# A change to a kernel

A Trainium2 kernel in Tile. Each change is traced through the code before it is run; then its result is given, and at the end why.

## The inputs

From the reference program:

~~~python
kernel_name = 'mk_adj_resnorm_d2_adj_512_afa544'
def setup_inputs(seed: int = 0):
    np.random.seed(seed)
    _w = jnp.asarray
    def _rec_inputs():
        import jax
        import jax.numpy as jnp
        _gk = jax.random.key(seed)
        x = -0.0002928 + 1 * jax.random.normal(jax.random.fold_in(_gk, 1), (64, 256, 512), jnp.float32)
        _a = jax.random.bernoulli(jax.random.fold_in(_gk, 2), 0.125, (256, 256))
        _af = _a.astype(jnp.float32)
        adj = _af
        return x, adj
    x, adj = _rec_inputs()
    def _L0_gnn_setup():
        import jax, jax.numpy as jnp
        import numpy as np
        B, N, D, H = (4, 2048, 512, 8)
        HD = D // H
        key = jax.random.key(seed)
        ks = jax.random.split(key, 10)
        x = jax.random.normal(ks[0], (B, N, D), dtype=jnp.float32)
        adj = (jax.random.uniform(ks[1], (N, N)) < 0.1).astype(jnp.float32)
        s = 1.0 / np.sqrt(D)
        Wq = jax.random.normal(ks[2], (D, D), dtype=jnp.float32) * s
        Wk = jax.random.normal(ks[3], (D, D), dtype=jnp.float32) * s
        Wv = jax.random.normal(ks[4], (D, D), dtype=jnp.float32) * s
        Wo = jax.random.normal(ks[5], (D, D), dtype=jnp.float32) * s
        bq = jnp.zeros((D,), jnp.float32)
        bk = jnp.zeros((D,), jnp.float32)
        bv = jnp.zeros((D,), jnp.float32)
        bo = jnp.zeros((D,), jnp.float32)
        return {'x': x, 'adj': adj, 'Wq': Wq, 'bq': bq, 'Wk': Wk, 'bk': bk, 'Wv': Wv, 'bv': bv, 'Wo': Wo, 'bo': bo}
    _L0_gnn_all = _L0_gnn_setup()
    _L0_gnn_in = {k: v for k, v in _L0_gnn_all.items() if k in ('Wq', 'bq', 'Wk', 'bk', 'Wv', 'bv', 'Wo', 'bo', )}
    del _L0_gnn_all
    def _L1_gnn_setup():
        import jax, jax.numpy as jnp
        import numpy as np
        B, N, D, O = (8, 4096, 512, 512)
        key = jax.random.key(seed)
        k1, k2, k3, k4 = jax.random.split(key, 4)
        x = jax.random.normal(k1, (B, N, D), dtype=jnp.float32)
        adj = jax.random.uniform(k2, (N, N), dtype=jnp.float32)
        weight = jax.random.normal(k3, (D, O), dtype=jnp.float32) * 0.02
        bias = jax.random.normal(k4, (O,), dtype=jnp.float32) * 0.02
        return {'x': x, 'adj': adj, 'weight': weight, 'bias': bias}
    _L1_gnn_all = _L1_gnn_setup()
    _L1_gnn_in = {k: v for k, v in _L1_gnn_all.items() if k in ('weight', 'bias', )}
    del _L1_gnn_all
    return {
        "x": x,
        "adj": adj,
        "L0_gnn_Wq": _L0_gnn_in["Wq"],
        "L0_gnn_bq": _L0_gnn_in["bq"],
        "L0_gnn_Wk": _L0_gnn_in["Wk"],
        "L0_gnn_bk": _L0_gnn_in["bk"],
        "L0_gnn_Wv": _L0_gnn_in["Wv"],
        "L0_gnn_bv": _L0_gnn_in["bv"],
        "L0_gnn_Wo": _L0_gnn_in["Wo"],
        "L0_gnn_bo": _L0_gnn_in["bo"],
        "L1_gnn_weight": _L1_gnn_in["weight"],
        "L1_gnn_bias": _L1_gnn_in["bias"],
    }
~~~

## The kernel

This version passes the check below.

~~~python
import math
from contextlib import ExitStack
import concourse.bass as bass
import concourse.tile as tile
from concourse import mybir
from concourse.masks import make_identity
F32 = mybir.dt.float32
F32R = mybir.dt.float32r
I32 = mybir.dt.int32
AF = mybir.ActivationFunctionType
OP = mybir.AluOpType
AX = mybir.AxisListType
P = 128
H = 8
EPS = 1e-5
FINE = 4096.0
MASKED = -1000000000.0
RANGE = 1e15
def tile_adj_resnorm(tc, x, adj, wq, bq, wk, bk, wv, bv, wo, bo, w1, b1, out):
    good = fast(tc, x, adj, wq, bq, wk, bk, wv, bv, wo, bo, w1, b1, out)
    with tc.If(good < P):
        general(tc, x, adj, wq, bq, wk, bk, wv, bv, wo, bo, w1, b1, out)
def fast(tc, x, adj, wq, bq, wk, bk, wv, bv, wo, bo, w1, b1, out):
    nc = tc.nc
    B, N, D = x.shape
    HD = D // H
    DC = D // P
    NC = N // P
    NP = B // 2
    HF = D // 2
    assert B % 2 == 0 and B > 2 and D == 512 and N == 256 and HD == 64
    qscale = 1.0 / math.sqrt(HD)
    xc = x.rearrange("(t b) (c p) d -> t b c p d", b=2, p=P)
    xb = x.rearrange("(t b) (m i) (d q j) -> t d q i (b m) j", b=2, i=32, d=DC, q=4)
    xr = x.rearrange("(t b) (c p) d -> t p b c d", b=2, p=P)
    outr = out.rearrange("(t b) (c p) d -> t b p c d", b=2, p=P)
    ctx = ExitStack()
    pool = lambda name, bufs, **kw: ctx.enter_context(tc.tile_pool(name=name, bufs=bufs, **kw))
    cpool = pool("consts", 1)
    xpool = pool("xp", 1)
    stage = pool("stage", 4)
    parts = pool("parts", 4)
    chunks = pool("chunks", 3)
    differences = pool("differences", 4)
    wring = pool("wr", 6)
    scratch = pool("scratch", 1, space=bass.MemoryType.DRAM)
    rpool = pool("rp", 2)
    one = pool("one", 1)
    qk = pool("qk", 3)
    four = pool("four", 4)
    small = pool("small", 2)
    ps_at = pool("ps_at", 4, space=bass.MemoryType.PSUM)
    ps_mm = pool("ps_mm", 4, space=bass.MemoryType.PSUM)
    XC, R, XF, XG, XL, XD, Q, K, V, E, SM, O, HL, Y, ST, CP, CUT = ({} for _ in range(17))
    def load_x(p, i):
        if p < NP:
            t = XC[p, i] = stage.tile([P, D], F32, name="x")
            for q in range(4):
                nc.sync.dma_start(t[q * 32:(q + 1) * 32].rearrange("i (m j) -> i m j", j=32), xb[p, i, q])
    def load_r(p):
        if p < NP:
            t = rpool.tile([P, 2, NC, D], F32, name="r")
            nc.sync.dma_start(t, xr[p])
            R[p] = [t[:, b] for b in range(2)]
    ones = cpool.tile([P, 32], F32, name="ones")
    nc.gpsimd.memset(ones, 1.0)
    for i in range(4):
        t = XC[0, i] = four.tile([P, D], F32, name="v")
        nc.sync.dma_start(t, xc[0, i // 2, i % 2])
    ident = one.tile([P, P], F32, name="zc")
    make_identity(nc, ident)
    def by_partition(b, name):
        t = cpool.tile([P, DC], F32, name=name)
        nc.sync.dma_start(t, b.rearrange("(c p) -> p c", p=P))
        return t
    def on_all(b, name):
        t = cpool.tile([P, D], F32, name=name)
        nc.sync.dma_start(t, b.partition_broadcast(P))
        return t
    SOURCE = dict(v=wv, q=wq, k=wk, o=wo, l=w1)
    WP, SCRATCH, RAW = {}, {}, {}
    STREAM = [(name, p, i) for w in range(1, NP - 1) for name, p in
              (("o", w - 1), ("v", w + 1), ("q", w + 1), ("k", w + 1),
               *([("l", w - 1)] if w < NP - 2 else [("o", w), ("l", w - 1)])) for i in range(3)]
    def load_w(n=1):
        for _ in range(n):
            if STREAM:
                name, p, i = STREAM.pop(0)
                t = wring.tile([P, DC, D], F32R, name="wr")
                nc.gpsimd.dma_start(t, SCRATCH[name, i])
                WP[name, p, i] = t
    def raw_weight(name, tiles, queue):
        for i in range(3):
            SCRATCH[name, i] = scratch.tile([P, DC, D], F32, name=f"{name}{i}")
        n = DC // len(tiles)
        for i, t in enumerate(tiles):
            for k in range(n):
                RAW[name, i * n + k] = t[:, k]
            w = SOURCE[name][i * n * P:(i + 1) * n * P]
            if name == "o":
                for a in range(n):
                    queue.dma_start(t[:, a], w.rearrange("(h a i) e -> a h i e", h=4, a=2)[a])
            else:
                queue.dma_start(t, w.rearrange("(c p) e -> p c e", p=P))
    def split_w(name, k):
        high, low, diff = (parts.tile([P, D], F32R, name=n) for n in ("high", "low", "diff"))
        cut = one.tile([P, D], F32, name="cut")
        cut_low(RAW[name, k], cut, low)
        difference(RAW[name, k], low, diff)
        nc.scalar.activation(high, cut, AF.Copy)
        nc.scalar.activation(low, low.bitcast(F32), AF.Copy, scale=FINE)
        nc.scalar.activation(diff, diff.bitcast(F32), AF.Copy, scale=-1 / FINE)
        for i, part in enumerate((high, low, diff)):
            nc.sync.dma_start(SCRATCH[name, i][:, k], part.bitcast(F32))
    LOADS = [(1 + n // 4, n % 4) for n in range(4 * NP - 4)]
    def load_next():
        if LOADS:
            load_x(*LOADS.pop(0))
    def cut_low(a, cut, low):
        nc.vector.tensor_scalar(cut.bitcast(I32), a.bitcast(I32), -int(FINE), None, op0=OP.bitwise_and)
        nc.vector.tensor_tensor(low, a, cut, op=OP.subtract)
    def difference(a, low, diff):
        nc.vector.scalar_tensor_tensor(diff, low.bitcast(F32), -(FINE + 1), a, op0=OP.mult, op1=OP.add)
    raw_weight("v", [four.tile([P, 2, D], F32, name="o") for _ in range(2)], nc.scalar)
    nc.scalar.activation(small.tile([P, 1], F32, name="table"), ones[:, 0:1], AF.Exp)
    whole = lambda: [rpool.tile([P, DC, D], F32, name="r")]
    raw_weight("q", whole(), nc.sync)
    bq_s, bk_s = by_partition(bq, "bq"), by_partition(bk, "bk")
    raw_weight("k", whole(), nc.sync)
    adj_s = one.tile([P, NC, N], F32, name="sm")
    nc.sync.dma_start(adj_s, adj.rearrange("(c p) m -> p c m", p=P))
    for _ in range(4):
        load_next()
    bv_s = cpool.tile([P, DC], F32, name="bv")
    for d in range(DC):
        nc.sync.dma_start(bv_s[:, d:d + 1], bv.rearrange("(g h a i u) -> g a h i u", h=4, a=2, i=32, u=1)[d // 2, d % 2])
    bo_s, b1_s = on_all(bo, "bo"), on_all(b1, "b1")
    power = cpool.tile([P, 4], F32, name="power")
    nc.gpsimd.memset(power, -0.5)
    adjT = cpool.tile([P, NC, N], F32R, name="adjT")
    mask = adjT.bitcast(F32)
    acc = cpool.tile([P, N // 32], F32, name="acc")
    def adj_t():
        pt = ps_mm.tile([P, NC, N], F32, name="mm")
        for mc in range(NC):
            for c in range(NC):
                nc.tensor.transpose(pt[:, mc, c * P:(c + 1) * P], adj_s[:, c, mc * P:(mc + 1) * P], ident)
        nc.vector.tensor_copy(adjT, pt)
        square = one.tile([P, NC, N], F32, name="vc")
        nc.vector.tensor_tensor(square, adj_s, adj_s, op=OP.mult)
        nc.vector.tensor_tensor(square, square, adj_s, op=OP.not_equal)
        nc.vector.memset(acc, 0.0)
        nc.vector.tensor_reduce(acc[:, 0:1], square, AX.XY, OP.max)
        nc.vector.tensor_scalar(acc, acc, RANGE * RANGE, None, op0=OP.mult)
    def bv_wo():
        wide = one.tile([P, DC, P], F32, name="vc")
        nc.vector.tensor_copy(wide, bv_s[:, :, None].to_broadcast([P, DC, P]))
        pm = ps_mm.tile([P, D], F32, name="mm")
        for d in range(DC):
            nc.tensor.matmul(pm, wide[:, d, :], RAW["o", d], start=d == 0, stop=d == DC - 1)
        nc.vector.tensor_tensor(bo_s, bo_s, pm, op=OP.add)
    due = []
    def later(n, f, *args):
        due.append([n, f, args])
    def tick():
        for d in due:
            d[0] -= 1
        ready = [d for d in due if d[0] <= 0]
        due[:] = [d for d in due if d[0] > 0]
        for _, f, args in ready:
            f(*args)
    BANKS = {}
    def x_t(p, i):
        xs = XC.pop((p, i))
        if p == 0:
            pt = ps_mm.tile([P, DC, P], F32, name="mm")
            if i == 0:
                for d in range(DC):
                    if d % 2 == 0:
                        t = qk.tile([P, 2, D], F32, name="kT")
                    XF[p, d] = t[:, d % 2]
            for d in range(DC):
                nc.tensor.transpose(pt[:, d, :], xs[:, d * P:(d + 1) * P], ident)
            for d in range(DC):
                to = XF[p, d][:, i * P:(i + 1) * P]
                if d % 2:
                    nc.scalar.activation(to, pt[:, d], AF.Copy)
                else:
                    nc.vector.tensor_copy(to, pt[:, d])
        else:
            if p > 1:
                XF[p, i] = xpool.tile([P, D], F32, name="xT")
                XC[p, i] = xs
            elif i % 2 == 0:
                t = four.tile([P, 2, D], F32, name="o")
                XF[p, i], XF[p, i + 1] = t[:, 0], t[:, 1]
            nc.vector.transpose(XF[p, i], xs)
            if p == 1:
                load_next()
    def x_parts(p, k):
        XG[p, k], XL[p, k] = (parts.tile([P, D], F32R, name=n) for n in ("high", "low"))
        cut_low(XF[p, k], XC[p, k], XL[p, k])
        later(1, x_high, p, k)
    def x_diff(p, k):
        XD[p, k] = parts.tile([P, D], F32R, name="diff")
        difference(XF.pop((p, k)), XL[p, k], XD[p, k])
    def x_high(p, k):
        nc.scalar.activation(XG[p, k], XC.pop((p, k)), AF.Copy)
        load_next()
    def chunk_parts(name, p, j):
        a = (O if name == "o" else Y)[p, j // 2][:, j % 2].rearrange("p k i -> p (k i)")
        cut = one.tile([P, D], F32, name="cut")
        high, low = (chunks.tile([P, D], F32R, name=n) for n in ("chigh", "clow"))
        diff = differences.tile([P, D], F32R, name="cdiff")
        cut_low(a, cut, low)
        difference(a, low, diff)
        CP[name, p, j] = high, low, diff
        CUT[name, p, j] = cut
        later(1, chunk_high, name, p, j)
    def chunk_high(*chunk):
        if chunk in CUT:
            nc.scalar.activation(CP[chunk][0], CUT.pop(chunk), AF.Copy)
    def operands(name, p, j, i, k):
        if (name, p, i) in WP:
            w = WP[name, p, i][:, k]
            rows = CP[name, p, j][i][:, k * P:(k + 1) * P] if name in "ol" else (XG, XL, XD)[i][p, k]
        else:
            w, rows = RAW[name, k], XF[p, k]
        if name in "vqk":
            return (rows[:, j * P:(j + 1) * P], w) if name == "v" else (w[:, j * P:(j + 1) * P], rows)
        return rows, w
    def part_product(pm, name, p, j, i):
        begins = (name, p, 1) in WP
        for k in range(DC):
            nc.tensor.matmul(pm, *operands(name, p, j, i, k), start=k == 0 and i == begins, stop=k == DC - 1,
                             skip_group_check=True)
    def near(name, p, j):
        chunk_high(name, p, j)
        pm = BANKS[name, p, j] = ps_mm.tile([P, D], F32, name="mm")
        if (name, p, 1) in WP:
            part_product(pm, name, p, j, 1)
        part_product(pm, name, p, j, 0)
        if (name, p, 1) in WP:
            nc.scalar.activation(pm, pm, AF.Copy, scale=1 + 1 / FINE)
    def far(name, p, j):
        pm = BANKS.pop((name, p, j))
        if (name, p, 2) in WP:
            part_product(pm, name, p, j, 2)
        b, c = divmod(j, 2)
        if name in "ol":
            r = R[p][b][:, c]
            if p < NP - 2:
                if j == 0:
                    ST[p, name] = small.tile([P, 4], F32, name="sums")
                nc.vector.scalar_tensor_tensor(r, pm, 1.0, r, op0=OP.mult, op1=OP.add, accum_out=ST[p, name][:, j:j + 1])
                if j == 3:
                    norm(p, name)
            else:
                nc.vector.tensor_tensor(r, r, pm, op=OP.add)
                norm_tile(p, name, j)
        elif name == "v":
            if c == 0:
                V[p, b] = four.tile([P, NC, D], F32, name="v")
            nc.scalar.activation(V[p, b][:, c], pm, AF.Copy)
        else:
            T, bias = (K, bk_s) if name == "k" else (Q, bq_s)
            if c == 0:
                T[p, b] = qk.tile([P, 2, 2, N], F32, name=name + "T")
            nc.scalar.activation(T[p, b][:, c].rearrange("p b i -> p (b i)"), pm, AF.Identity, bias=bias[:, j:j + 1])
    UNITS = [(g, b) for g in range(2) for b in range(2)]
    def scores(p, u):
        g, b = UNITS[u]
        for kc in range(NC):
            sc = [ps_at.tile([P, 2, N], F32, name="at") for s in range(2)]
            for a in range(2):
                for s in range(2):
                    r = slice(s * HD, (s + 1) * HD)
                    nc.tensor.matmul(sc[s][:, a, :], K[p, g][r, a, b, kc * P:(kc + 1) * P], Q[p, g][r, a, b, :],
                                     start=True, stop=True)
            e = E[p, u, kc] = one.tile([P, 2, 2, N], F32, name=f"e{kc}")
            for s in range(2):
                nc.scalar.activation(e[:, s], sc[s], AF.Exp, scale=qscale)
            later(1 + kc, masked, p, u, kc)
    def masked(p, u, kc):
        e = E[p, u, kc].rearrange("p s a n -> p (s a) n")
        nc.vector.tensor_tensor(e, e, mask[:, kc:kc + 1, :].to_broadcast([P, 4, N]), op=OP.mult)
        if kc:
            later(1, summed, p, u)
    def summed(p, u):
        sm = SM[p, u] = one.tile([P, 2, 2, N], F32, name="sm")
        nc.vector.tensor_tensor(sm, E[p, u, 0], E[p, u, 1], op=OP.add)
    def values(p, u):
        g, b = UNITS[u]
        if g == 0:
            O[p, b] = four.tile([P, NC, DC, P], F32, name="o")
        while (p, u) not in SM:
            tick()
        e = [E.pop((p, u, kc)) for kc in range(NC)]
        sm = SM.pop((p, u))
        at = ps_at.tile([P, 2, N], F32, name="at")
        for h in range(4):
            nc.tensor.matmul(at[h * 32:(h + 1) * 32, 0, :], ones, sm[:, h % 2, h // 2, :], start=True, stop=True)
        zc = one.tile([P, N], F32, name="zc")
        nc.scalar.activation(zc, at[:, 0, :], AF.Copy)
        at = ps_at.tile([P, 2, N], F32, name="at")
        for a in range(2):
            for kc in range(NC):
                for h in range(4):
                    col = g * HF + h * HD + a * 32
                    nc.tensor.matmul(at[h * 32:(h + 1) * 32, a, :], V[p, b][:, kc, col:col + 32],
                                     e[kc][:, h % 2, h // 2, :], start=kc == 0, stop=kc == NC - 1)
        vc = one.tile([P, 2, N], F32, name="vc")
        nc.scalar.activation(vc, at, AF.Copy)
        divided(p, u, vc, zc)
    def divided(p, u, vc, zc):
        g, b = UNITS[u]
        z = one.tile([P, N], F32, name="z")
        nc.vector.transpose(z, zc)
        z1 = z.rearrange("p (j k) -> p j k", k=32)[:, :, 0]
        rz = small.tile([P, N // 32], F32, name="rz")
        nc.vector.reciprocal(rz, z1)
        rs = one.tile([P, N], F32, name="zc")
        nc.vector.transpose(rs, rz[:, :, None].to_broadcast([P, N // 32, 32]))
        nc.vector.tensor_tensor(O[p, b][:, :, 2 * g:2 * g + 2].rearrange("p c a i -> p a c i"),
                                vc.rearrange("p a (c i) -> p a c i", c=NC),
                                rs.rearrange("p (c i) -> p c i", c=NC)[:, None].to_broadcast([P, 2, NC, P]), op=OP.mult)
        seen = small.tile([P, N // 32], F32, name="seen")
        nc.gpsimd.tensor_tensor(seen, rz, z1, op=OP.add)
        nc.gpsimd.tensor_tensor(acc, acc, seen, op=OP.add)
    def biased(p, b, bias):
        nc.vector.tensor_tensor(R[p][b], R[p][b], bias[:, None, :].to_broadcast([P, NC, D]), op=OP.add)
    def with_bo(p, b):
        biased(p, b, bo_s)
    def norm(p, name):
        mean = small.tile([P, 4], F32, name="mean")
        nc.vector.tensor_scalar(mean, ST.pop((p, name)), -1 / D, None, op0=OP.mult)
        squares = small.tile([P, 4], F32, name="squares")
        for j in range(4):
            later(1 + j // 2, squared, p, j, mean, squares)
        later(2, inverse_roots, p, name, mean, squares)
    def squared(p, j, mean, squares):
        waste = one.tile([P, D], mybir.dt.bfloat16, name="z")
        nc.scalar.activation(waste, R[p][j // 2][:, j % 2], AF.Square, bias=mean[:, j:j + 1], accum_out=squares[:, j:j + 1])
    def inverse_roots(p, name, mean, squares):
        nc.vector.tensor_scalar(squares, squares, 1 / D, EPS, op0=OP.mult, op1=OP.add)
        rstd = small.tile([P, 4], F32, name="rstd")
        nc.gpsimd.tensor_tensor(rstd, squares, power, op=OP.pow)
        later(1, less_of, p, name, 0, mean, rstd)
    def norm_tile(p, name, j):
        st = small.tile([P, nc.vector.BN_STATS_DIM], F32, name="st")
        nc.vector.bn_stats(st, R[p][j // 2][:, j % 2])
        mv = small.tile([P, nc.vector.BN_AGGR_DIM], F32, name="mv")
        nc.vector.bn_aggr(mv, st)
        ve = small.tile([P, 1], F32, name="ve")
        nc.vector.tensor_scalar(ve, mv[:, 1:2], EPS, None, op0=OP.add)
        rstd = small.tile([P, 1], F32, name="rstd1")
        nc.gpsimd.tensor_tensor(rstd, ve, power[:, 0:1], op=OP.pow)
        mean = small.tile([P, 1], F32, name="mean1")
        nc.vector.tensor_scalar(mean, mv[:, 0:1], -1.0, None, op0=OP.mult)
        later(1, less_of, p, name, j, mean, rstd)
    def less_of(p, name, j, mean, rstd):
        n = rstd.shape[1]
        less = small.tile([P, n], F32, name=f"less{n}")
        nc.vector.tensor_tensor(less, mean, rstd, op=OP.mult)
        for i in range(n):
            later(1 + i // 2, normed, p, name == "l", j + i, rstd[:, i:i + 1], less[:, i:i + 1])
    def normed(p, layer, j, rstd, less):
        b, c = divmod(j, 2)
        r = R[p][b][:, c]
        nc.scalar.activation(r, r, AF.Identity, scale=rstd, bias=less)
        if layer and p >= NP - 2:
            nc.sync.dma_start(outr[p, b, :, c], r)
        elif layer and c:
            nc.sync.dma_start(outr[p, b], R[p][b])
        if layer and j == 3:
            R.pop(p)
            if p + 2 < NP - 1:
                load_r(p + 2)
        if layer == 0 and c and (b == 0 or p >= NP - 2):
            for half in range(2):
                later(1 + half, halves, p, b, half)
    def halves(p, b, half):
        if p < NP - 2 or b == 0:
            hl = one.tile([P, 2, NC, HF], F32R, name=f"hl{half}")
        else:
            hl = qk.tile([P, 2, NC, HF], F32R, name=("qT", "kT")[half])
        HL[p, b, half] = hl
        r = R[p][b][:, :, half * HF:(half + 1) * HF]
        nc.scalar.activation(hl[:, 0], r, AF.Copy)
        nc.vector.tensor_tensor(hl[:, 1], r, hl[:, 0].bitcast(F32), op=OP.subtract)
    def adj_x(p, i):
        b, half = divmod(i, 2)
        if half == 0:
            Y[p, b] = four.tile([P, NC, DC, P], F32, name="o")
        while (p, b, half) not in HL:
            tick()
        hl = HL.pop((p, b, half))
        pm = ps_mm.tile([P, 2, N], F32, name="mm")
        for j in range(2):
            for mc in range(NC):
                for i in range(2):
                    nc.tensor.matmul(pm[:, j, :], hl[:, i, mc, j * P:(j + 1) * P], adjT[:, mc, :],
                                     start=mc == 0 and i == 0, stop=mc == NC - 1 and i == 1)
        nc.scalar.activation(Y[p, b][:, :, 2 * half:2 * half + 2].rearrange("p c j i -> p j c i"), pm.rearrange("p j (c i) -> p j c i", c=NC), AF.Copy)
        if half:
            later(1, biased, p, b, b1_s)
        if p < NP - 2 and b == 0:
            later(1, halves, p, 1, half)
    LAGGED = []
    def caught_up(n=0):
        while len(LAGGED) > n:
            name, p, j = LAGGED.pop(0)
            far(name, p, j)
            if j == 3 and (name, p, 2) in WP:
                load_w()
    def block(name, p, j):
        near(name, p, j)
        if j == 3 and (name, p, 0) in WP:
            load_w(2)
        LAGGED.append((name, p, j))
        caught_up(2 if (name, p, 0) in WP else 0)
    def between(w):
        ahead, behind = w + 1, w - 1
        b = lambda name: [(block, name, behind if name in "ol" else ahead, j) for j in range(4)]
        v, q, k, o, l = (b(n) for n in "vqkol")
        c = lambda name, p: [(chunk_parts, name, p, j) for j in range(4)]
        y = [(adj_x, behind, i) for i in range(4)]
        bo_steps = [(with_bo, w, b) for b in range(2)]
        x_steps = [(x_t, w + 2, i) for i in range(4) if w + 2 < NP]
        x1 = [[s for f in (x_t, x_parts) for s in [(f, w + 2, i)] if w + 2 < NP] for i in range(4)]
        x2 = [[(x_diff, w + 2, i)] if w + 2 < NP else [] for i in range(4)]
        slot, f1 = [None], [(caught_up, 1)]
        f0 = [(caught_up,)]
        split = lambda name: [(split_w, name, i) for i in range(4)]
        mixed = lambda m, n: [s for pair in zip(m, n) for s in pair]
        halves_tiles = lambda: [one.tile([P, 2, D], F32, name=f"hl{i}") for i in range(2)]
        if w == -1:
            return [(x_t, 0, i) for i in range(4)] + mixed(v, split("v")) + mixed(q, split("q")) + [(adj_t,)] + \
                mixed(k, x_steps)
        if w == 0:
            raw_weight("o", halves_tiles(), nc.sync)
            PENDING[:] = [s for m, n in zip(x1, x2) for s in m + n]
            return slot + mixed(v, split("k")) + slot + q[:3] + split("o") + [(bv_wo,), (load_w, 3)] + \
                [(lambda: raw_weight("l", halves_tiles(), nc.sync),)] + slot + q[3:] + k[:2] + split("l") + \
                [(load_r, 0)] + slot + k[2:] + bo_steps + c("o", w)[:2] + \
                [(load_w, 3), (load_r, 1)]
        co, cl = c("o", behind), c("l", behind)
        seq = slot + co[2:3] + o[:1] + f1 + co[3:] + o[1:2] + PENDING[:6] + o[2:] + PENDING[6:] + f1 + slot + f0 + v + q[:1] + slot + q[1:2] + f1 + \
            y[:1] + f0 + y[1:2] + q[2:3] + (cl[:2] if w < NP - 2 else []) + y[2:3] + f0 + y[3:] + q[3:] + \
            (cl[2:3] if w < NP - 2 else []) + k[:1] + bo_steps + slot + k[1:2]
        PENDING[:] = x1[3] + x2[3]
        if w == NP - 2:
            co = c("o", w)
            return seq + k[2:3] + co[:1] + k[3:] + co[1:2] + [(block, "o", w, 0)] + cl[:1] + [(block, "o", w, 1)] + cl[1:2]
        seq += k[2:] + x1[0] + l[:1] + f1 + x2[0] + x1[1] + x2[1] + l[1:2] + cl[3:] + \
            l[2:3] + c("o", w)[:1] + x1[2] + x2[2] + l[3:] + f1 + c("o", w)[1:2]
        return seq
    PENDING = []
    def slot(before, unit):
        if before[0] >= 0:
            values(*before)
        scores(*unit)
    def steps(seq, units):
        for step in seq:
            if step is None:
                before = units.pop(0)
                step = slot, before, units[0]
            f, *args = step
            f(*args)
            if f in (block, slot, adj_x, values, split_w):
                tick()
    def window(w):
        steps(between(w), [(w - 1, 3)] + [(w, u) for u in range(4)])
    def last_window():
        p, q = NP - 2, NP - 1
        for name, r in (("o", p), ("l", p - 1)):
            for i in range(3):
                for to in range(r + 1, NP):
                    WP[name, to, i] = WP[name, r, i]
        def rows_of_q():
            R[q] = [four.tile([P, NC, D], F32, name="v") for b in range(2)]
            for b in range(2):
                nc.sync.dma_start(R[q][b], xr[q][:, b])
        pairs = {"r": p - 1, "p": p, "q": q}
        def some(what):
            for word in what.split():
                if word == "slot":
                    yield None
                elif word == "f":
                    yield (caught_up,)
                elif word[0] == "y":
                    yield from ((caught_up,), *((adj_x, pairs[word[1]], 2 * int(word[2]) + i) for i in range(2)))
                else:
                    yield chunk_parts if word[0] == "c" else block, word[-3], pairs[word[-2]], int(word[-1])
        bo_steps = [(with_bo, q, b) for b in range(2)]
        seq = [None, (rows_of_q,), *some("lr0 cop2 lr1 cop3 op2 clr2 op3 clr3 f slot yp0 lr2 yp1"), *bo_steps,
               *some("slot coq0 lr3 coq1 oq0 clp0 oq1 clp1 f slot lp0 clp2 lp1 clp3 yq0"), (values, q, 3),
               *some("lp2 coq2 lp3 coq3 oq2 clq0 oq3 f clq1 lq0 lq1 yq1 clq2 clq3 lq2 lq3 f")]
        steps(seq, [(p, 3), (q, 0), (q, 2), (q, 1), (q, 3)])
        while due:
            tick()
    with tc.manual_schedule(engines={mybir.EngineType.PE, mybir.EngineType.DVE}):
        window(-1)
    with tc.manual_schedule(engines={mybir.EngineType.PE}):
        window(0)
    with tc.manual_schedule(engines={mybir.EngineType.PE, mybir.EngineType.Activation, mybir.EngineType.DVE}):
        for w in range(1, NP - 1):
            window(w)
    with tc.manual_schedule(engines={mybir.EngineType.PE}):
        last_window()
    good = one.tile([P, N // 32], F32, name="good")
    nc.vector.tensor_scalar(good, acc, RANGE, None, op0=OP.is_le)
    least = one.tile([P, 1], F32, name="least")
    nc.vector.tensor_reduce(least, good, AX.X, OP.min)
    count = ps_mm.tile([P, 1], F32, name="mm")
    nc.tensor.matmul(count[0:32], ones, least, start=True, stop=True)
    n_good = one.tile([1, 1], mybir.dt.int32, name="n_good")
    nc.vector.tensor_copy(n_good, count[0:1])
    got = nc.values_load(n_good[0:1, 0:1], min_val=0, max_val=P,
                         skip_runtime_bounds_check_because="it counts partitions")
    ctx.close()
    return got
def general(tc, x, adj, wq, bq, wk, bk, wv, bv, wo, bo, w1, b1, out):
    nc = tc.nc
    B, N, D = x.shape
    DC, NC, G, HG = D // P, N // P, 2, H // 2
    xr = x.rearrange("b (c p) d -> b p c d", p=P)
    outr = out.rearrange("b (c p) d -> b p c d", p=P)
    with ExitStack() as ctx:
        cpool = ctx.enter_context(tc.tile_pool(name="g_consts", bufs=1))
        work = ctx.enter_context(tc.tile_pool(name="g_work", bufs=1))
        small = ctx.enter_context(tc.tile_pool(name="g_small", bufs=2))
        ps_sc = ctx.enter_context(tc.tile_pool(name="g_sc", bufs=1, space=bass.MemoryType.PSUM))
        ps_mm = ctx.enter_context(tc.tile_pool(name="g_mm", bufs=2, space=bass.MemoryType.PSUM))
        ident = cpool.tile([P, P], F32, name="g_ident")
        make_identity(nc, ident)
        def weights(w, name):
            t = cpool.tile([P, DC, D], F32, name=name)
            nc.sync.dma_start(t, w.rearrange("(c p) e -> p c e", p=P))
            return t
        def on_all(b, name):
            t = cpool.tile([P, D], F32, name=name)
            nc.sync.dma_start(t, b.partition_broadcast(P))
            return t
        def by_partition(b, name):
            t = cpool.tile([P, DC], F32, name=name)
            nc.sync.dma_start(t, b.rearrange("(c p) -> p c", p=P))
            return t
        wq_s, wk_s, wv_s = weights(wq, "g_wq"), weights(wk, "g_wk"), weights(wv, "g_wv")
        wo_s, w1_s = weights(wo, "g_wo"), weights(w1, "g_w1")
        bq_s, bk_s = by_partition(bq, "g_bq"), by_partition(bk, "g_bk")
        bv_s, bo_s, b1_s = on_all(bv, "g_bv"), on_all(bo, "g_bo"), on_all(b1, "g_b1")
        adj_s = cpool.tile([P, NC, N], F32, name="g_adj")
        nc.sync.dma_start(adj_s, adj.rearrange("(c p) m -> p c m", p=P))
        mask = cpool.tile([P, NC, N], F32, name="g_mask")
        nc.vector.tensor_scalar(mask, adj_s, -1.0, 1.0, op0=OP.mult, op1=OP.add)
        nc.vector.tensor_scalar(mask, mask, MASKED, None, op0=OP.mult)
        adjT = cpool.tile([P, NC, N], F32, name="g_adjT")
        pt = ps_mm.tile([P, NC, N], F32, name="g_mm")
        for mc in range(NC):
            for c in range(NC):
                nc.tensor.transpose(pt[:, mc, c * P:(c + 1) * P], adj_s[:, c, mc * P:(mc + 1) * P], ident)
        nc.vector.tensor_copy(adjT, pt)
        power = cpool.tile([P, 1], F32, name="g_power")
        nc.gpsimd.memset(power, -0.5)
        def flipped(to, rows, c):
            pt = ps_mm.tile([P, DC, P], F32, name="g_mm")
            for d in range(DC):
                nc.tensor.transpose(pt[:, d, :], rows[:, c, d * P:(d + 1) * P], ident)
            nc.vector.tensor_copy(to[:, :, c * P:(c + 1) * P], pt)
        def product(left, right, n):
            pm = ps_mm.tile([P, n], F32, name="g_mm")
            for d in range(DC):
                nc.tensor.matmul(pm, left(d), right(d), start=d == 0, stop=d == DC - 1)
            return pm
        def layer_norm(y, res, pm):
            nc.vector.tensor_tensor(y, pm, res, op=OP.add)
            st = small.tile([P, nc.vector.BN_STATS_DIM], F32, name="g_st")
            nc.vector.bn_stats(st, y)
            mv = small.tile([P, nc.vector.BN_AGGR_DIM], F32, name="g_mv")
            nc.vector.bn_aggr(mv, st)
            ve = small.tile([P, 1], F32, name="g_ve")
            nc.vector.tensor_scalar(ve, mv[:, 1:2], EPS, None, op0=OP.add)
            rstd = small.tile([P, 1], F32, name="g_rstd")
            nc.gpsimd.tensor_tensor(rstd, ve, power, op=OP.pow)
            nc.vector.tensor_scalar(y, y, mv[:, 0:1], rstd, op0=OP.subtract, op1=OP.mult)
        with tc.For_i(0, B, 1) as i:
            X = work.tile([P, NC, D], F32, name="g_x")
            nc.sync.dma_start(X, xr[bass.ds(i, 1)].rearrange("o p c d -> p (o c) d"))
            XT = work.tile([P, DC, N], F32, name="g_xT")
            for c in range(NC):
                flipped(XT, X, c)
            QT = work.tile([P, DC, N], F32, name="g_qT")
            KT = work.tile([P, DC, N], F32, name="g_kT")
            for w, b, to in ((wq_s, bq_s, QT), (wk_s, bk_s, KT)):
                for c in range(DC):
                    pm = product(lambda d: w[:, d, c * P:(c + 1) * P], lambda d: XT[:, d, :], N)
                    nc.vector.tensor_scalar(to[:, c, :], pm, b[:, c:c + 1], None, op0=OP.add)
            nc.vector.tensor_scalar(QT, QT, 1.0 / math.sqrt(D // H), None, op0=OP.mult)
            V = work.tile([P, NC, D], F32, name="g_v")
            for c in range(NC):
                pm = product(lambda d: XT[:, d, c * P:(c + 1) * P], lambda d: wv_s[:, d, :], D)
                nc.vector.tensor_tensor(V[:, c, :], pm, bv_s, op=OP.add)
                nc.vector.tensor_tensor(X[:, c, :], X[:, c, :], bo_s, op=OP.add)
            O = work.tile([P, NC, D], F32, name="g_o")
            for c in range(NC):
                for g in range(G):
                    sc = ps_sc.tile([P, 2, HG // 2, N], F32, name="g_sc")
                    for a in range(HG // 2):
                        for s in range(2):
                            r = slice(s * 64, (s + 1) * 64)
                            nc.tensor.matmul(sc[:, s, a, :], QT[r, g * 2 + a, c * P:(c + 1) * P],
                                             KT[r, g * 2 + a, :], start=True, stop=True)
                    e = work.tile([P, HG, N], F32, name="g_e")
                    nc.vector.tensor_tensor(e, sc.rearrange("p s a n -> p (s a) n"),
                                            mask[:, c:c + 1, :].to_broadcast([P, HG, N]), op=OP.add)
                    top = small.tile([P, HG], F32, name="g_top")
                    nc.vector.tensor_reduce(top, e, AX.X, OP.max, negate=True)
                    total = small.tile([P, HG], F32, name="g_total")
                    for j in range(HG):
                        nc.scalar.activation(e[:, j, :], e[:, j, :], AF.Exp, bias=top[:, j:j + 1],
                                             accum_out=total[:, j:j + 1])
                    rs = small.tile([P, HG], F32, name="g_rs")
                    nc.vector.reciprocal(rs, total)
                    eT = work.tile([P, NC, HG, P], F32, name="g_eT")
                    for kc in range(NC):
                        pt = ps_mm.tile([P, HG, P], F32, name="g_mm")
                        for j in range(HG):
                            nc.tensor.transpose(pt[:, j, :], e[:, j, kc * P:(kc + 1) * P], ident)
                        nc.vector.tensor_copy(eT[:, kc], pt)
                    pv = ps_mm.tile([P, HG, 64], F32, name="g_mm")
                    for j in range(HG):
                        h = g * HG + 2 * (j % 2) + j // 2
                        for kc in range(NC):
                            nc.tensor.matmul(pv[:, j, :], eT[:, kc, j, :], V[:, kc, h * 64:(h + 1) * 64],
                                             start=kc == 0, stop=kc == NC - 1)
                    for j in range(HG):
                        h = g * HG + 2 * (j % 2) + j // 2
                        nc.vector.tensor_scalar(O[:, c, h * 64:(h + 1) * 64], pv[:, j, :], rs[:, j:j + 1], None,
                                                op0=OP.mult)
            for c in range(NC):
                flipped(XT, O, c)
            for c in range(NC):
                pm = product(lambda d: XT[:, d, c * P:(c + 1) * P], lambda d: wo_s[:, d, :], D)
                layer_norm(X[:, c, :], X[:, c, :], pm)
            for d in range(DC):
                pm = ps_mm.tile([P, N], F32, name="g_mm")
                for mc in range(NC):
                    nc.tensor.matmul(pm, X[:, mc, d * P:(d + 1) * P], adjT[:, mc, :], start=mc == 0,
                                     stop=mc == NC - 1)
                nc.vector.tensor_copy(QT[:, d, :], pm)
            for c in range(NC):
                nc.vector.tensor_tensor(X[:, c, :], X[:, c, :], b1_s, op=OP.add)
                pm = product(lambda d: QT[:, d, c * P:(c + 1) * P], lambda d: w1_s[:, d, :], D)
                layer_norm(V[:, c, :], X[:, c, :], pm)
            nc.sync.dma_start(outr[bass.ds(i, 1)].rearrange("o p c d -> p (o c) d"), V)
_INS = ['x', 'adj', 'L0_gnn_Wq', 'L0_gnn_bq', 'L0_gnn_Wk', 'L0_gnn_bk', 'L0_gnn_Wv', 'L0_gnn_bv',
        'L0_gnn_Wo', 'L0_gnn_bo', 'L1_gnn_weight', 'L1_gnn_bias']
_OUTS = [((64, 256, 512), 'float32')]
def kernel(**inputs):
    import numpy as _np
    import concourse.bacc as _bacc
    import concourse.tile as _tile
    from concourse import mybir as _mybir
    from concourse.bass_utils import run_bass_kernel_spmd as _run
    nc = _bacc.Bacc("TRN2", target_bir_lowering=False, num_devices=1)
    arrays, args = {}, []
    for name in _INS:
        a = _np.ascontiguousarray(inputs[name])
        arrays[f"in_{name}_dram"] = a
        args.append(nc.dram_tensor(f"in_{name}_dram", a.shape, _mybir.dt.from_np(a.dtype), kind="ExternalInput").ap())
    for i, (shape, dtype) in enumerate(_OUTS):
        dt = _mybir.dt.from_np(_np.dtype(dtype))
        args.append(nc.dram_tensor(f"out_{i}_dram", shape, dt, kind="ExternalOutput").ap())
    with _tile.TileContext(nc) as tc:
        tile_adj_resnorm(tc, *args)
    r = _run(nc, [arrays], core_ids=[0])
    got = tuple(r.results[0][f"out_{i}_dram"] for i in range(len(_OUTS)))
    return got[0]
~~~

## The check

Each version is built for the chip and then run in the instruction-level simulator with its race detector on. The run must end, and the outputs must be finite and agree with the reference within bounds. A version can fail by a data race, a semaphore race, a deadlock, NaN or inf, wrong values, a read of memory that it has not written, or a refusal by the build. The simulator fills memory that was never written with NaN and refuses most reads of bytes that still belong to an earlier tile. Tile gives a tile its slot at its first write; tiles of one tag take their slots in the order in which the code first writes them, while other ready work may be reordered; a deadlock over slots is found when the kernel is built. The race detector takes semaphore waits and drains, with what follows from them, as order. Queue order serves between TensorE's matmuls and transposes, except in the row-tile case below; on another engine it does not order a compute instruction's write after an earlier compute instruction's read, whatever the distance. It also counts as data races, when nothing orders them, two engines on one PSUM bank and 32-partition quadrant, reads included; two matmuls from different row tiles of one tiling mode into one bank and quadrant; and two Pool instructions in which different Q7 cores both read or both write the same 16 partitions, the cores being counted from each operand's start partition. A wait on an engine's compute instruction covers its earlier compute instructions. Most reads of SBUF or PSUM bytes last written under another tensor's name are refused, padding included.

## Change 1, to the kernel above

~~~diff
--- before.py
+++ after.py
@@ -103,7 +103,11 @@
             else:
                 queue.dma_start(t, w.rearrange("(c p) e -> p c e", p=P))
     def split_w(name, k):
-        high, low, diff = (parts.tile([P, D], F32R, name=n) for n in ("high", "low", "diff"))
+        if name == "l":
+            high, low = (chunks.tile([P, D], F32R, name=n) for n in ("chigh", "clow"))
+            diff = differences.tile([P, D], F32R, name="cdiff")
+        else:
+            high, low, diff = (parts.tile([P, D], F32R, name=n) for n in ("high", "low", "diff"))
         cut = one.tile([P, D], F32, name="cut")
         cut_low(RAW[name, k], cut, low)
         difference(RAW[name, k], low, diff)
@@ -170,6 +174,8 @@
         for _, f, args in ready:
             f(*args)
     BANKS = {}
+    DEEP = [("l", NP - 3, 1), ("l", NP - 3, 3)] + [(n, p, j) for n in "ol" for p in (NP - 2, NP - 1) for j in (1, 3)]
+    DEEP.remove(("o", NP - 2, 1))
     def x_t(p, i):
         xs = XC.pop((p, i))
         if p == 0:
@@ -210,8 +216,11 @@
     def chunk_parts(name, p, j):
         a = (O if name == "o" else Y)[p, j // 2][:, j % 2].rearrange("p k i -> p (k i)")
         cut = one.tile([P, D], F32, name="cut")
-        high, low = (chunks.tile([P, D], F32R, name=n) for n in ("chigh", "clow"))
-        diff = differences.tile([P, D], F32R, name="cdiff")
+        if (name, p, j) in DEEP:
+            high, low, diff = (parts.tile([P, D], F32R, name=n) for n in ("high", "low", "diff"))
+        else:
+            high, low = (chunks.tile([P, D], F32R, name=n) for n in ("chigh", "clow"))
+            diff = differences.tile([P, D], F32R, name="cdiff")
         cut_low(a, cut, low)
         difference(a, low, diff)
         CP[name, p, j] = high, low, diff
@@ -439,13 +448,12 @@
                 mixed(k, x_steps)
         if w == 0:
             raw_weight("o", halves_tiles(), nc.sync)
-            PENDING[:] = [s for m, n in zip(x1, x2) for s in m + n]
+            x_all = [s for m, n in zip(x1, x2) for s in m + n]
             return slot + mixed(v, split("k")) + slot + q[:3] + split("o") + [(bv_wo,), (load_w, 3)] + \
-                [(lambda: raw_weight("l", halves_tiles(), nc.sync),)] + slot + q[3:] + k[:2] + split("l") + \
-                [(load_r, 0)] + slot + k[2:] + bo_steps + c("o", w)[:2] + \
-                [(load_w, 3), (load_r, 1)]
+                [(lambda: raw_weight("l", halves_tiles(), nc.sync),)] + slot + q[3:] + k[:2] + x_all[:6] + \
+                [(load_r, 0)] + slot + k[2:] + x_all[6:] + bo_steps + c("o", w)[:2] + [(load_w, 3), (load_r, 1)]
         co, cl = c("o", behind), c("l", behind)
-        seq = slot + co[2:3] + o[:1] + f1 + co[3:] + o[1:2] + PENDING[:6] + o[2:] + PENDING[6:] + f1 + slot + f0 + v + q[:1] + slot + q[1:2] + f1 + \
+        seq = slot + co[2:3] + o[:1] + f1 + co[3:] + o[1:2] + PENDING[:6] + o[2:] + PENDING[6:] + f1 + slot + f0 + (mixed(v, split("l")) if w == 1 else v) + q[:1] + slot + q[1:2] + f1 + \
             y[:1] + f0 + y[1:2] + q[2:3] + (cl[:2] if w < NP - 2 else []) + y[2:3] + f0 + y[3:] + q[3:] + \
             (cl[2:3] if w < NP - 2 else []) + k[:1] + bo_steps + slot + k[1:2]
         PENDING[:] = x1[3] + x2[3]
@@ -493,9 +501,9 @@
                 else:
                     yield chunk_parts if word[0] == "c" else block, word[-3], pairs[word[-2]], int(word[-1])
         bo_steps = [(with_bo, q, b) for b in range(2)]
-        seq = [None, (rows_of_q,), *some("lr0 cop2 lr1 cop3 op2 clr2 op3 clr3 f slot yp0 lr2 yp1"), *bo_steps,
-               *some("slot coq0 lr3 coq1 oq0 clp0 oq1 clp1 f slot lp0 clp2 lp1 clp3 yq0"), (values, q, 3),
-               *some("lp2 coq2 lp3 coq3 oq2 clq0 oq3 f clq1 lq0 lq1 yq1 clq2 clq3 lq2 lq3 f")]
+        seq = [None, (rows_of_q,), *some("cop2 cop3 lr0 clr2 lr1 clr3 op2 op3 f slot yp0 lr2 yp1"), *bo_steps,
+               *some("slot coq0 coq1 lr3 clp0 clp1 oq0 oq1 f clp2 clp3 slot lp0 lp1 yq0"), (values, q, 3),
+               *some("coq2 coq3 lp2 lp3 clq0 clq1 oq2 oq3 f lq0 lq1 yq1 clq2 clq3 lq2 lq3 f")]
         steps(seq, [(p, 3), (q, 0), (q, 2), (q, 1), (q, 3)])
         while due:
             tick()
@@ -506,7 +514,7 @@
     with tc.manual_schedule(engines={mybir.EngineType.PE, mybir.EngineType.Activation, mybir.EngineType.DVE}):
         for w in range(1, NP - 1):
             window(w)
-    with tc.manual_schedule(engines={mybir.EngineType.PE}):
+    with tc.manual_schedule(engines={mybir.EngineType.PE, mybir.EngineType.Activation, mybir.EngineType.DVE}):
         last_window()
     good = one.tile([P, N // 32], F32, name="good")
     nc.vector.tensor_scalar(good, acc, RANGE, None, op0=OP.is_le)
~~~

### Trace

1. The diff, hunk by hunk.
   - `split_w`: for name "l" the parts come from tags `chigh`/`clow` (3 slots each) and `cdiff` (4) instead of `high`/`low`/`diff` (4 each).
   - `DEEP`: a list of chunks; its entries are ("l",NP-3,1), ("l",NP-3,3), and o and l of the last two pairs at j = 1 and 3, less ("o",NP-2,1).
   - `chunk_parts`: chunks in `DEEP` use `high`/`low`/`diff`; the others stay as before.
   - `between(0)`: `split("l")` leaves window 0, and the twelve x steps of pair 2 move into it (`x_all`). `PENDING` is no longer filled there.
   - `between(1)`: `v` becomes `mixed(v, split("l"))`.
   - `last_window`: the words are reordered, so chunk parts come in consecutive pairs.
   - The last window's `manual_schedule` gains Activation and DVE.

2. Is `PENDING` safe when `between(0)` no longer sets it? It is bound by `PENDING = []` before any window runs. For w = 1, `PENDING[:6]` and `PENDING[6:]` are empty, and `PENDING[:] = x1[3] + x2[3]` fills it again for w = 2. Pair 2's steps are now in window 0, each i as x_t, x_parts, x_diff. Tag `xT` has one slot, and `XF.pop` in `x_diff` comes before the next `x_t`. This closes.

3. Do pair 2's parts fit in window 0? The `high` tag sees split k (4), split o (4), then four `XG`. Each split tile ends with its DMA to `SCRATCH`. With "l" gone from this tag, the pair-2 tiles simply take the freed slots and are read by v, q and k of window 1. Stage tiles of pair 2 were loaded by `load_next` in `x_t(1, i)`. This closes.

4. Does any `load_w` for "l" precede the writing of `SCRATCH["l", i]`? The stream order is o0, v2, q2, k2, l0, three pieces each. Window 0 takes o0 and v2. In window 1, o's end takes q2, v's end takes k2, and q's j = 3 is the first to take l0. All four `split_w("l", ·)` lie in the v section, earlier than q[3]. The loads read written scratch.

5. Do the chunk slots hold for the split of l? `f0` (`caught_up` with 0) precedes the v section, so all four o blocks of pair 0 have been traced through `far`. Their chunk tiles have no later reader, and the four splits rotate through 3 and 4 slots. The `cut` slot of each split is read by `nc.scalar.activation(high, cut, AF.Copy)` in the same step. This closes too.

6. Where does raw l live until it is split? `raw_weight("l", halves_tiles(), nc.sync)` puts it in two tiles from pool `one` (1 slot per tag): tag `hl0` holds RAW["l",0] and RAW["l",1], and tag `hl1` holds RAW["l",2] and RAW["l",3]. The next users of these tags are the tiles of `halves`: `one.tile([P, 2, NC, HF], F32R, name=f"hl{half}")`. Is every split traced before the `halves` that takes its slot? Formerly all four splits were in window 0. Now they share window 1 with `norm(0, "o")`, so the ticks must be counted.

7. Window 1 before v: `slot, co[2], o0, f1, co[3], o1, o2, o3, f1, slot, f0`. After o3, `caught_up(2)` leaves o2 and o3. `f1` does far(o2). The slot ticks. `f0` does far(o3), and at j == 3 this calls `norm(0, "o")`, with p = 0 < NP-2. It files `squared` j = 0, 1 at 1, `squared` j = 2, 3 at 2, and `inverse_roots` at 2.

8. Then v and split alternate, and both `block` and `split_w` are in the tuple that ticks:
   - v0, tick 1: squared 0, 1.
   - split 0 (reads RAW 0, `hl0`), tick 2: squared 2, 3; `inverse_roots`, which files `less_of` at 1.
   - v1, tick 3: `less_of`, which files normed 0, 1 at 1 and normed 2, 3 at 2.
   - split 1 (reads RAW 1, `hl0`), tick 4: normed 0, 1. For j = 1, `layer == 0 and c and (b == 0 ...)` holds, so `halves(0, 0, 0)` is filed at 1 and `halves(0, 0, 1)` at 2.
   - v2, tick 5: normed 2, 3, then `halves(0,0,0)`, which takes `hl0`. Its last reader, split 1, was already traced, so this one is fine.
   - split 2 (reads RAW 2, `hl1`), tick 6: `halves(0,0,1)`, which takes `hl1`.
   - v3, tick 7.
   - split 3 reads RAW 3, still in the old `hl1` tile.

9. Could the `hl1` takeover at tick 6 simply wait for split 3? The new tile gets its slot at its first write, `nc.scalar.activation(hl[:, 0], r, AF.Copy)`, and `hl1` is free only once all readers of the old tile are done. One of those is split 3's `cut_low(RAW[name, k], cut, low)` and `difference(RAW[name, k], low, diff)`, all on VectorE. Window 1 runs under `manual_schedule` with PE, Activation and DVE, so VectorE keeps the traced order. Ahead of split 3 on VectorE stands `nc.vector.tensor_tensor(hl[:, 1], r, hl[:, 0].bitcast(F32), op=OP.subtract)` of `halves(0,0,1)`, which reads what that ScalarE copy writes. The cycle is: ScalarE copy into new `hl1` → release of old `hl1` → split 3 on VectorE → the subtract ahead of it on VectorE → the ScalarE copy.

10. Does any line break the cycle? `hl1` has a single slot in pool `one`. The condition `p < NP - 2 or b == 0` sends pair 0 to that tag and not to `qk`. No slot step stands between `f0` and split 3, so `values` adds no ticks, and extra ticks would only bring the takeover earlier. ScalarE is in traced order as well, so its copy cannot be put after split 3's work. Nothing printed frees it.

11. The last window, briefly. With `cop2 cop3` adjacent, cop3's `cut` waits for `chunk_high(cop2)`, which ScalarE reaches after the scaling of lr0. That scaling needs only lr0's chunk 0 products, traced earlier, and the third of four `mm` banks (o0 and o1 hold two). So no cycle appears there. For `cdiff`, cop0, cop1, clr0 and cop2 fill four slots; block lr0 does far(o,p,0) and frees one before clr2. The rest of that window was not counted as fully.

12. Weighing: data dependencies, scratch order and the early x steps hold up. The fault met first is the one-slot tag `hl1`: `halves(0,0,1)` falls at tick 6, one split too early, while RAW["l",3] is still unread and two engines are held to traced order. It does not depend on timing, since the order is fixed when the code is traced. The forecast is a deadlock over slots, found at the build.

Verdict before the run: it deadlocks (chance of passing: 5 in 100).

### Result

The version deadlocked.

~~~text
DeadlockException: Deadlock detected!
Tile x_1617 (needed by I-1618, InstDMACopy from kernel.py::59) is waiting for a slot of tag 'x' (without tag= or offset=, a tile's tag is its name) of pool 'stage' (bufs=4); all of that tag's slots are held by x_847, x_853, x_973, x_979.
Tile r_1986 (needed by I-1987, InstDMACopy from kernel.py::63) is waiting for a slot of tag 'r' (without tag= or offset=, a tile's tag is its name) of pool 'rp' (bufs=2); all of that tag's slots are held by r_790, r_913.
Tile wr_1352 (needed by I-1353, InstDMACopy from kernel.py::90) is waiting for a slot of tag 'wr' (without tag= or offset=, a tile's tag is its name) of pool 'wr' (bufs=6); all of that tag's slots are held by wr_1052, wr_1054, wr_1130, wr_1243, wr_1245, wr_911.
Tile hl1_1230 (needed by I-1231, InstActivation from kernel.py::398) is waiting for a slot of tag 'hl1' (without tag= or offset=, a tile's tag is its name) of pool 'one' (bufs=1); all of that tag's slots are held by hl1_690.
Tile at_1327 (needed by I-1329, InstMatmult from kernel.py::287) is waiting for a slot of tag 'at' (without tag= or offset=, a tile's tag is its name) of pool 'ps_at' (bufs=4); all of that tag's slots are held by at_1282, at_1289, at_1318, at_1319.
If the tiles on a line above must be live at the same time, raise bufs= for their tag or give some of them another tag.
  line 683, in kernel: with _tile.TileContext(nc) as tc:
~~~

## Trying a fix

Steps 8 and 9 found it: `hl1_1230` (I-1231) is the new `halves` tile, `hl1_690` raw l, unread by split 3. Splits must finish by tick 6. A like cycle: the last window's `clp3` stands before the slot whose tick traces `chunk_high` for `clp2`.

~~~diff
--- before.py
+++ after.py
@@ -454,5 +454,5 @@
                 [(load_r, 0)] + slot + k[2:] + x_all[6:] + bo_steps + c("o", w)[:2] + [(load_w, 3), (load_r, 1)]
         co, cl = c("o", behind), c("l", behind)
-        seq = slot + co[2:3] + o[:1] + f1 + co[3:] + o[1:2] + PENDING[:6] + o[2:] + PENDING[6:] + f1 + slot + f0 + (mixed(v, split("l")) if w == 1 else v) + q[:1] + slot + q[1:2] + f1 + \
+        seq = slot + co[2:3] + o[:1] + f1 + co[3:] + o[1:2] + PENDING[:6] + o[2:] + PENDING[6:] + f1 + slot + f0 + (split("l")[:2] + mixed(v, split("l")[2:]) + v[2:] if w == 1 else v) + q[:1] + slot + q[1:2] + f1 + \
             y[:1] + f0 + y[1:2] + q[2:3] + (cl[:2] if w < NP - 2 else []) + y[2:3] + f0 + y[3:] + q[3:] + \
             (cl[2:3] if w < NP - 2 else []) + k[:1] + bo_steps + slot + k[1:2]
@@ -503,5 +503,5 @@
         bo_steps = [(with_bo, q, b) for b in range(2)]
         seq = [None, (rows_of_q,), *some("cop2 cop3 lr0 clr2 lr1 clr3 op2 op3 f slot yp0 lr2 yp1"), *bo_steps,
-               *some("slot coq0 coq1 lr3 clp0 clp1 oq0 oq1 f clp2 clp3 slot lp0 lp1 yq0"), (values, q, 3),
+               *some("slot coq0 coq1 lr3 clp0 clp1 oq0 oq1 f clp2 slot clp3 lp0 lp1 yq0"), (values, q, 3),
                *some("coq2 coq3 lp2 lp3 clq0 clq1 oq2 oq3 f lq0 lq1 yq1 clq2 clq3 lq2 lq3 f")]
         steps(seq, [(p, 3), (q, 0), (q, 2), (q, 1), (q, 3)])
~~~

Splits now fill steps 1, 2, 4 and 6; `hl0` is retaken at tick 5, `hl1` at tick 6, after their readers. In the last window, `squared` 2 and 3 wait on `z` from `divided` and precede `chunk_high` of `clp2`; moving `clp3` behind that slot frees VectorE. Every later chunk pair has a block whose tick frees `cut`, and `high`, `chigh`, `diff` and `cdiff` fit. A missed slot under the stricter order remains the risk. Chance of passing: 82 in 100.

The patched version passed the check.

The run confirms that both hunks together pass the check, though not on a chip; neither hunk ran alone, so the last-window cycle stays a reading of the code. The patch cures the fault and gives up some alternation of v with split l, and `clp3` next to `clp2`. The forecast's "Every later chunk pair has a block whose tick frees `cut`" is loose for `clq2 clq3`: `near` of `lq2`, before that block's tick, traces the `chunk_high` of `clq2` that `clq3` waits for.

## Why change 1 failed

The check's text gives the rule of a slot at the first write, and the message shows `hl1_690` still holding the tag's one slot; that split 3 has still to read it follows from the code. Traced order on VectorE alone turns that wait into a cycle; ScalarE's order, named in steps 10 and 12, also held but is not needed for it. Before the change, window 0 traced every split of l, so no `halves` could come first, and the last window left Activation and DVE free to be reordered.

On a chip. The build stops while the instructions are being ordered, so no program exists and nothing reaches a chip.

The trace in hindsight. The forecast was right, and steps 8 to 10 decided it by counting ticks from `norm(0, "o")`.

One phrase of step 1 is too wide: in the reordered last window `clr2` and `clr3` are not a consecutive pair, since `lr1` stands between them. Nothing in the forecast rests on it.

Step 11 left the last window partly counted, and the build's message names no tile of it. Counted further, `clp2 clp3 slot` gives a cycle through tag `z`. `squared` 2 and 3 run in that slot's tick ahead of `chunk_high` for `clp2`, and wait for `divided`, which stands behind `clp3` on VectorE. No run showed this cycle by itself.

The patched version keeps PE, Activation and DVE in traced order there, with `clp3` moved behind the slot, and passed. The early x steps of step 3 stand in it as well.

To carry over. When work that reads a tile is moved later, under a schedule that fixes the order of the reader's engine, count the ticks of deferred steps to see whether a later tile that needs the same slot is first written before the moved reader is traced. The wait becomes a cycle if work ahead of the reader on its engine depends on that write.
